# A change to a kernel

A Trainium2 kernel in raw Bass. Each change is traced through the code before it is run; then its result is given, and at the end why.

## The inputs

From the reference program:

~~~python
kernel_name = 'mk_seq_postln_d2_jaxref_r8_7d7fcf'
~~~

The reference program's inputs, by name, type and shape:

~~~text
L0_attn_x: float32 [8, 256, 128]
L0_attn_Wq: float32 [128, 128]
L0_attn_bq: float32 [128]
L0_attn_Wk: float32 [128, 128]
L0_attn_bk: float32 [128]
L0_attn_Wv: float32 [128, 128]
L0_attn_bv: float32 [128]
L0_attn_Wo: float32 [128, 128]
L0_attn_bo: float32 [128]
L0_ffn_Ws: float32 [128, 8]
L0_ffn_bs: float32 [8]
L0_ffn_W1: float32 [8, 128, 512]
L0_ffn_b1: float32 [8, 512]
L0_ffn_W2: float32 [8, 512, 128]
L0_ffn_b2: float32 [8, 128]
L1_attn_Wq: float32 [128, 128]
L1_attn_bq: float32 [128]
L1_attn_Wl: float32 [128, 32]
L1_attn_bl: float32 [32]
L1_attn_Wk: float32 [32, 128]
L1_attn_bk: float32 [128]
L1_attn_Wv: float32 [32, 128]
L1_attn_bv: float32 [128]
L1_attn_Wo: float32 [128, 128]
L1_attn_bo: float32 [128]
L1_ffn_keys: float32 [16, 128]
L1_ffn_w1: float32 [16, 512, 128]
L1_ffn_b1: float32 [16, 512]
L1_ffn_w2: float32 [16, 128, 512]
L1_ffn_b2: float32 [16, 128]
L1_ffn_rw: float32 [16, 128]
L1_ffn_rb: float32 [16]
~~~

## The kernel

This version passes the check below. Parts that the changes do not touch are left out, as marked.

~~~python
from contextlib import ExitStack
import numpy as np
import concourse.bass as bass
from concourse import mybir
F32 = mybir.dt.float32
F16 = mybir.dt.float16
BF16 = mybir.dt.bfloat16
I32 = mybir.dt.int32
ALU = mybir.AluOpType
ACT = mybir.ActivationFunctionType
AX = mybir.AxisListType
P = 128
TOK = 2048
# ... lines 14 to 28 left out
CAP = TOK // E0
TOPK = 4
# ... lines 31 to 33 left out
NJT = [E0 * CAP // P, TOK * TOPK // P]
NPAIR = NJT[1] + E1 - 1
RING, XRING, NEXT = 32, 8, 6
# ... lines 37 to 46 left out
LOW, NROUND, COARSE = 9, 10, 7
# ... lines 48 to 50 left out
def turn_step(t):
    if t < RING:
        return -1 if t == 0 else -((12 - 11 * t) // 16) - (t >= NEXT)
    return min(t - 2, 21 - -(4 + 11 * (t - 31)) // 8)
def copy_step(p):
    return max(0, p + (p >= NEXT // 2))
# ... lines 57 to 60 left out
TURNS = {p: [t for t in range(NJT[1]) if turn_step(t) == p] for p in range(-1, NPAIR + 4)}
COPIES = {p: [q for q in TURNS if TURNS[q] and copy_step(q) == p] for p in range(NPAIR)}
TURN_OF = {t: p for p in TURNS for t in TURNS[p]}
LISTS = {p: [t for t in range(NJT[1]) if list_step(t) == p] for p in range(-1, NPAIR + 4)}
def program(nc, d):
    ctx = ExitStack()
    with ctx:
        def sb(name, shape, dt=F32):
            return ctx.enter_context(nc.sbuf_tensor(name, shape, dt))
        def sem(name):
            return ctx.enter_context(nc.semaphore(name))
# ... lines 72 to 76 left out
        steps_at = sb("steps_at", [P, NROUND, 8])
# ... lines 78 to 154 left out
        risen = sb("risen", [P, 1])
# ... lines 156 to 158 left out
        cand = sb("cand", [P, 2, 8])
# ... lines 160 to 183 left out
        key_bits, low_bits = searched[:, 0, :].bitcast(I32), searched[:, 1, :].bitcast(I32)
        key_high, key_low, key_fine = searched[:, 2, :], searched[:, 3, :], searched[:, 4, :]
# ... lines 186 to 197 left out
        before = sb("before", [P, P], BF16)
# ... lines 199 to 202 left out
        slot_at = sb("slot_at", [P, NJT[1]])
# ... lines 204 to 211 left out
        lom = sb("lom", [P, NJT[1]])
# ... lines 213 to 215 left out
        slot_expert = sb("slot_expert", [P, NJT[1]])
# ... lines 217 to 220 left out
        idx_g = sb("idx_g", [P, NJT[1]], I32)
        idx_s = sb("idx_s", [P, NJT[1]], I32)
        bank = [ctx.enter_context(nc.psum_tensor(f"bank{i}", [P, 512], F32)) for i in range(8)]
# ... lines 224 to 257 left out
        ot_ready = sem("ot_ready")
        bt_done = sem("bt_done")
        rden_ready = sem("rden_ready")
        on_ready = sem("on_ready")
        ox_done = sem("ox_done")
        ox_ready = sem("ox_ready")
        pj_done = sem("pj_done")
        y_ready = sem("y_ready")
        batch_stats = sem("batch_stats")
        var_ready = sem("var_ready")
        rstd_ready = sem("rstd_ready")
        scale_ready = sem("scale_ready")
        neg_ready = sem("neg_ready")
        tail_dve = sem("tail_dve")
        tail_pool = sem("tail_pool")
        turned = sem("turned")
        xt_ready = sem("xt_ready")
        br_ready = sem("br_ready")
        root_ready = sem("root_ready")
        shift_ready = sem("shift_ready")
        join_dve = sem("join_dve")
        join_act = sem("join_act")
        join_turned = sem("join_turned")
        join_xt = sem("join_xt")
        count_ready = sem("count_ready")
        wr_ready = sem("wr_ready")
        ksq_done = sem("ksq_done")
        lg_done = sem("lg_done")
        rstep = sem("rstep")
        lsh_ready = sem("lsh_ready")
        lexp_ready = sem("lexp_ready")
        xsq_ready = sem("xsq_ready")
        prob_ready = sem("prob_ready")
        prob_turned = sem("prob_turned")
# ... lines 292 to 299 stand in the diff
        rank_done = sem("rank_done")
        gate_ready = sem("gate_ready")
        gt_done = sem("gt_done")
        gt_ready = sem("gt_ready")
        gb_done = sem("gb_done")
        w_in = sem("w_in")
        sel_ready = sem("sel_ready")
        rh_done = sem("rh_done")
        nrow_ready = sem("nrow_ready")
        lo_done = sem("lo_done")
        indj_ready = sem("indj_ready")
        ej_done = sem("ej_done")
        first_listed = sem("first_listed")
        pairs_ready = sem("pairs_ready")
        scratch_in = sem("scratch_in")
        xs_in = [sem("xs_in0"), sem("xs_in1")]
        odd_back = sem("odd_back")
        even_back = [sem(f"even_back{i}") for i in range(4)]
        own_back = [sem(f"own_back{i}") for i in range(4)]
# ... lines 319 to 324 stand in the diff
        scattered = [sem(f"scattered{i}") for i in range(4)]
        rank_step = sem("rank_step")
        taken = sem("taken")
        slice_back = [sem(f"slice_back{i}") for i in range(TOPK - 2)]
        end_back = [sem(f"end_back{i}") for i in range(4)]
        slot_open = sem("slot_open")
        tp_done = sem("tp_done")
        xsT_ready = sem("xsT_ready")
        h_done = sem("h_done")
        gelu_done = sem("gelu_done")
        eo_done = sem("eo_done")
        yo_ready = sem("yo_ready")
        gcol_ready = sem("gcol_ready")
        out_done = sem("out_done")
        row_ind = sem("row_ind")
        row_list = sem("row_list")
        row_ready = sem("row_ready")
        fetched = [sem(f"fetched{i}") for i in range(XRING)]
        sent = [sem(f"sent{i}") for i in range(4)]
        row_turned = sem("row_turned")
        rows_in = sem("rows_in")
        own_ready = sem("own_ready")
        pair_h = sem("pair_h")
        pair_gelu = sem("pair_gelu")
        pair_out = sem("pair_out")
        pair_gate = sem("pair_gate")
        pair_added = sem("pair_added")
        slot_clear = sem("slot_clear")
        N_FIRST, N_CONST, N_WEIGHT = 3, 16, 15
        def qk_of(lay, par):
            return (qk, rt1)[par] if lay == 1 else qk
        def st_bank(b, v):
            return bank[(STB + S1B)[v % 4] if last_batch(b) else STB[v % 2]]
        def last_batch(b):
            return isinstance(b, int) and b == NB - 1
        def proj_bank(b, t):
            return bank[2 * b + t if isinstance(b, int) and b < 2 else M5]
        def latent_bank(b):
            return bank[OTB if isinstance(b, int) and b == 1 else M5]
        xs = [d["xs0"], d["xs1"]]
        sums_d = [d["sum00"], d["sum01"], d["sum02"]]
        def wait_for(engine, semaphore, value):
            if not (isinstance(value, int) and value <= 0):
                engine.wait_ge(semaphore, value)
        def slot_steps(step):
            for j in range(FIRST, NJT[0] + LAST):
                step(j, j % 8)
        def pair_tables(engine, regs):
            engine.wait_ge(pairs_ready, 1)
            engine.load(regs, packed[0:1, 0:NWORD])
            return [engine.snap(r, donate=True, min_val=0, max_val=(1 << (4 * NIB)) - 1) for r in regs]
        def pair_expert(engine, regs, p):
            return engine.snap((regs[p // NIB] >> (4 * (p % NIB))) & 15, min_val=0, max_val=E1 - 1)
        def pair_slot(engine, e, p):
            return engine.snap((p - e) & (RING - 1), min_val=0, max_val=RING - 1)
        def turned_by(p):
            return max([0] + [t + 1 for t in TURN_OF if TURN_OF[t] <= p])
        def row_fetched(engine, t):
            engine.wait_ge(fetched[t % XRING], 16 * (t // XRING + 1))
        def landed(engine, kd, q):
            wait_for(engine, scattered[q], 4 * (kd - q) + 16)
        def tail_normalised(engine, lay):
            engine.wait_ge(tail_dve, 3 * (lay + 1))
            engine.wait_ge(tail_pool, 2 * (lay + 1))
# ... lines 389 to 396 stand in the diff
            return 4 * (n // 7) + n % 7 - 3
        def join_by_vector(n):
            return 2 if n in (0, 7) else 0
        def sum_buffer(j):
            e = j // (CAP // P)
            return 2 if e == E0 - 1 else e % 2
        def is_tile(j):
            return 0 <= j < NJT[0]
        block = ctx.enter_context(nc.Block())
        v4 = lambda t: t[:, :, :].rearrange("p t (h x) -> p t h x", x=HD)
        def rope(engine, lay, b, par):
            g = b + NB * lay
            halves = isinstance(b, int) and g == 0
            if not halves:
                engine.wait_ge(qkv_ready, 2 * g + 2)
            n = 2 * P // HD
            cos = ropec[:, :, :].unsqueeze(2).to_broadcast([P, 2, n, HD])
            sin = ropes[:, :, :].unsqueeze(2).to_broadcast([P, 2, n, HD])
            hh = HD // 2
            if not isinstance(b, int) or b > 0:
                engine.wait_ge(aug_ready, g)
            for t in range(2):
                if halves:
                    engine.wait_ge(qkv_ready, t + 1)
                engine.tensor_tensor(v4(rt1)[:, t], v4(qk)[:, t], cos[:, t], ALU.mult).then_inc(rope_step, 1)
                engine.tensor_tensor(v4(rt2)[:, t, :, 0:hh], v4(qk)[:, t, :, hh:HD], sin[:, t, :, 0:hh],
                                        ALU.mult).then_inc(rope_step, 1)
                engine.tensor_tensor(v4(rt2)[:, t, :, hh:HD], v4(qk)[:, t, :, 0:hh], sin[:, t, :, hh:HD],
                                        ALU.mult).then_inc(rope_step, 1)
            engine.wait_ge(rope_step, 7 * g + 6)
            engine.tensor_tensor(rt1[:, :, :], rt1[:, :, :], rt2[:, :, :], ALU.add).then_inc(rope_step, 1)
        def build_aug(engine, lay, b, par):
            g = b + NB * lay
# ... lines 430 to 454 left out
            for t in range(2):
                engine.tensor_tensor(A[:, t, 0:H, 2 * HD:3 * HD], s4[:, t, 0:H, :], A[:, t, 0:H, 0:HD],
                                        ALU.subtract)
                last = engine.tensor_tensor(A[:, t, H:2 * H, HD:2 * HD], s4[:, t, H:2 * H, :],
                                               A[:, t, H:2 * H, 0:HD], ALU.subtract)
            last.then_inc(aug_ready, 1)
        @block.sync
        def _(sp):
# ... lines 463 to 478 left out
            for n, dst in (("tri", tri), ("steps_at", steps_at), ("half_col", half_col), ("from_less", from_less), ("triX", triX), ("triC", triC),
# ... lines 480 to 539 left out
            def choices_in():
                for k in range(TOPK - 1):
                    if k == 0:
                        sp.wait_ge(count_ready, 1)
                    done = sp.value_load(n_slice[0:1, k:k + 1], min_val=16, max_val=4 * NJT[1])
# ... lines 545 to 551 left out
                for q in range(4):
                    sp.wait_ge(sent[q], 4 * NJT[1])
# ... lines 554 to 575 left out
        def _(pool):
# ... lines 577 to 597 left out
            def stream_and_bias(lay):
                nc.gpsimd.tensor_tensor(XB[:, :, :], X[:, :, :], bo[lay][:, :].unsqueeze(1).to_broadcast([P, NT, P]),
                                        ALU.add).then_inc(xb_ready, 1)
            def scale(n):
                t0, t1 = norm_tiles(n)
                pool.wait_ge(var_ready, n + 1)
                nc.gpsimd.tensor_scalar(mv[:, t0:t1, 1], mv[:, t0:t1, 1], EPS, None, ALU.add).then_inc(rstd_ready, 1)
# ... lines 605 to 614 left out
            def tail_normalise(lay):
                scale(7 * lay)
                pool.wait_ge(scale_ready, 7 * lay + 1)
                for c in (1, 2):
                    for t in range(4 * c, 4 * c + 4):
                        last = nc.gpsimd.tensor_scalar(X[:, t, :], Y[:, t, :], mv[:, t, 0:1], rstd[:, t:t + 1],
                                                       ALU.subtract, ALU.mult)
# ... lines 622 to 635 left out
            def pool_slots(j, s):
# ... lines 637 to 643 left out
                if is_tile(j - 4):
# ... lines 645 to 650 left out
                    if 4 <= j - 4 < NJT[0] - 2:
                        nc.gpsimd.indirect_dma_start(sums_d[sum_buffer(j - 4)], to, slot, None,
                                                     compute_op=ALU.add).then_inc(here, 16)
                    else:
                        nc.gpsimd.indirect_dma_start(sums_d[sum_buffer(j - 4)], to, slot, None).then_inc(here, 16)
            def row_gather(t):
# ... lines 657 to 660 left out
                pool.wait_ge(row_ready, t + 1)
# ... lines 662 to 671 left out
            def place_of_each_choice(n):
# ... lines 673 to 677 left out
                for r in range(4):
                    a, sh = r % 2, 1 << r
                    pool.wait_ge(rank_step, 6 * n + r + 1)
                    nc.gpsimd.tensor_tensor(cum[1 - a][:, at, Z:Z + E1], cum[a][:, at, Z:Z + E1],
                                            cum[a][:, at, Z - sh:Z + E1 - sh], ALU.add).then_inc(rank_step, 1)
                pool.wait_ge(rank_step, 6 * n + 5)
                nc.gpsimd.tensor_tensor(dest[:, at, :], cum[0][:, at, Z:Z + E1],
                                        row_base[:, at].unsqueeze(2).to_broadcast([P, m, E1]),
                                        ALU.add).then_inc(rank_step, 1)
# ... lines 687 to 723 left out
            for t in range(NJT[1]):
                row_scatter(t)
                if t + RING < NJT[1]:
                    row_gather(t + RING)
        @block.tensor
        def _(pe):
# ... lines 730 to 1075 left out
            def slot_bank(base, q):
                return bank[base + q % 2][:, 0:P]
            def pe_slots(j, s):
                if j < -1:
                    fill((0, 7, 0, 8, 4)[j - FIRST])
                if is_tile(j + 5):
                    q = (s + 5) % 2
                    pe.wait_ge(ind_ready, j + 6)
                    wait_for(pe, idx_ready, j + 4)
                    nc.tensor.matmul(bank[4 + q][:, 0:P + 1], ind[:, q, :], RH[:, 0:P + 1], start=True,
                                     stop=True).then_inc(list_done, 1)
                if j in (-2, -1):
                    fill((24, 8)[j + 2])
                if is_tile(j):
                    pe.wait_ge(xsT_ready, j + 1)
                    wait_for(pe, gelu_done, j - 1)
                    for f in range(NF):
                        last = nc.tensor.matmul(bank[2 + s % 2][:, P * f:P * f + P], W[:, j // (CAP // P), P * f:P * f + P],
                                                xsT[:, s % 4, :], start=True, stop=True)
                    last.then_inc(h_done, 1)
                if is_tile(j + 2):
                    q = (s + 2) % 4
                    pe.wait_ge(gathered[q], 4 * (j + 2 - q) + 16)
                    wait_for(pe, xsT_ready, j + 1)
                    nc.tensor.transpose(slot_bank(0, q), xg[:, q, 0:P], ident[:, :]).then_inc(tp_done, 1)
                if is_tile(j - 2):
                    q, e = (s - 2) % 4, (j - 2) // (CAP // P)
                    pe.wait_ge(gelu_done, j - 1)
                    wait_for(pe, yo_ready, j - 3)
                    nc.tensor.matmul(slot_bank(6, q), ident[:, e:e + 1].to_broadcast([P, P]), b2[0][:, :],
                                     start=True, stop=False)
                    for f in range(NF):
                        at = slice(W2AT + P * f, W2AT + P * f + P)
                        last = nc.tensor.matmul(slot_bank(6, q), hid[:, q, f, :], W[:, e, at], start=False,
                                                stop=(f == NF - 1))
                    last.then_inc(eo_done, 1)
            def row_list_of(t):
# ... lines 1113 to 1118 stand in the diff
                row_fetched(pe, t)
                p = TURN_OF[t]
                n = t - TURNS[p][0]
                if n == 0 and p > 0:
                    pe.wait_ge(rows_in, turned_by(p - 2))
                nc.tensor.transpose(bank[p % 2][:, P * n:P * n + P], xg[:, t % XRING, 0:P],
                                    ident[:, :]).then_inc(row_turned, 1)
            def pair_first(at, p):
                pe.wait_ge(rows_in, min(p + 1, NJT[1]))
                pe.wait_ge(w1_ready, p + 1)
                if p >= 2:
                    pe.wait_ge(pair_gelu, p - 1)
                for f in range(NF):
                    last = nc.tensor.matmul(bank[2 + p % 2][:, P * f:P * f + P], wc[:, p % 4, P * f:P * f + P],
                                            xsT2[:, bass.ds(at, 1), :], start=True, stop=True)
                last.then_inc(pair_h, 1)
            def pair_second(e, p):
                pe.wait_ge(pair_gelu, p + 1)
                if p >= 2:
                    pe.wait_ge(pair_added, p - 1)
                for f in range(NF):
                    last = nc.tensor.matmul(slot_bank(6, p), hid2[:, p % 4, f, :],
                                            W[:, bass.ds(e, 1), W2AT + P * f:W2AT + P * f + P], start=(f == 0),
                                            stop=(f == NF - 1))
                last.then_inc(pair_out, 1)
            def pair_steps():
                for t in LISTS[-1]:
                    if t == 4:
                        words = pair_tables(pe, pe_words)
                    fill((7, 0, 4, 5, 12, 0)[t])
                    row_list_of(t)
                    if t == 1:
                        fill(10)
                        pair_experts()
# ... lines 1153 to 1158 left out
                for p in range(NPAIR + 2):
# ... lines 1160 to 1168 left out
                    for t in LISTS[p]:
# ... lines 1170 to 1256 left out
        def _(act):
# ... lines 1258 to 1265 left out
            def max_queries(lay, i):
                g = i + NB * lay
                for part in range(2):
# ... lines 1269 to 1272 left out
                    nc.scalar.copy(QT2[:, at, :], half[M5][:, 2 * L * part:2 * L * part + 2 * L])\
                        .then_inc(tq2_ready, 1)
            def out_evac(lay, b):
                act.wait_ge(ox_done, b + NB * lay + 1)
                nc.scalar.copy(oxT[:, :], bank[M7][:, 0:L]).then_inc(ox_ready, 1)
# ... lines 1278 to 1328 left out
            def ot_evac(lay, b, pair):
# ... lines 1330 to 1333 left out
                nc.scalar.copy(OT[:, pair, :, :], bank[OTB][:, :]).then_inc(ot_ready, 1)
# ... lines 1335 to 1340 left out
            def keys_evac(lay, b, par, pair):
# ... lines 1342 to 1345 left out
                nc.scalar.copy(keyT[par][:, 2 * pair:2 * pair + 2, :],
                               half[M6][:, 2 * L * pair:2 * L * pair + 2 * L]).then_inc(kt_ready, 1)
            def front_evac(lay, b, par, t):
# ... lines 1349 to 1356 left out
                nc.scalar.copy(qk_of(lay, par)[:, t, :], proj_bank(b, t)[:, 0:2 * P])
                nc.scalar.copy(vraw[par][:, t, :], proj_bank(b, t)[:, 2 * P:3 * P]).then_inc(qkv_ready, 1)
# ... lines 1359 to 1366 left out
                else:
                    act.wait_ge(shift_ready, n - 3)
                for t in range(4 * (n % 4) + join_by_vector(n), 4 * (n % 4) + 4):
                    last = nc.scalar.activation(X[:, t, :], Y[:, t, :], ACT.Identity, bias=nmr[:, t:t + 1],
                                                scale=rstd[:, t:t + 1])
                last.then_inc(join_act, 1)
            def join_evac(c):
                act.wait_ge(join_turned, c + 1)
                nc.scalar.copy(XT[:, CH * c:CH * c + CH], bank[M7][:, :]).then_inc(join_xt, 1)
            def gates_evac(lay, E):
                for c in range(4):
                    act.wait_ge(gt_done, c + 1)
                    nc.scalar.copy(gateT[0:E, CH * c:CH * c + CH], bank[c][0:E, :]).then_inc(gt_ready, 1)
            def act_slots(j, s):
                if is_tile(j + 2):
                    q = (s + 2) % 4
                    act.wait_ge(tp_done, j + 3)
                    wait_for(act, h_done, j - 1)
                    nc.scalar.copy(xsT[:, q, :], bank[q % 2][:, 0:P]).then_inc(xsT_ready, 1)
                if is_tile(j):
                    q = s % 4
                    act.wait_ge(h_done, j + 1)
                    wait_for(act, eo_done, j - 3)
                    for f in range(NF):
                        last = nc.scalar.activation(hid[:, q, f, :], bank[2 + q % 2][:, P * f:P * f + P],
                                                    ACT.Gelu_apprx_tanh, bias=W[:, j // (CAP // P), WB + f:WB + f + 1])
                    last.then_inc(gelu_done, 1)
                if is_tile(j - 3):
                    q = (s - 3) % 4
                    act.wait_ge(gcol_ready, j - 2)
                    landed(act, j - 7, q)
                    act.wait_ge(eo_done, j - 2)
                    nc.scalar.activation(yo[:, q, :], bank[6 + q % 2][:, 0:P], ACT.Copy,
# ... lines 1400 to 1405 stand in the diff
                if t0 + m > RING:
                    act.wait_ge(pair_h, t0 + m - 1 - RING + E1)
                at = t0 % RING
                nc.scalar.copy(xsT2[:, at:at + m, :], bank[p % 2][:, 0:P * m].rearrange("p (n c) -> p n c", n=m)
                               ).then_inc(rows_in, m)
            act_words = [act.alloc_register(f"act_word{i}") for i in range(NWORD)]
            def expert_copied(e, p):
                if p >= 4:
                    act.wait_ge(pair_gelu, p - 3)
                nc.scalar.copy(wc[:, p % 4, :], W[:, bass.ds(e, 1), 0:W2AT].rearrange("p a f -> p (a f)")
                               ).then_inc(w1_ready, 1)
            def pair_hidden(p):
                act.wait_ge(pair_h, p + 1)
                if p >= 4:
                    act.wait_ge(pair_out, p - 3)
                for f in range(NF):
                    last = nc.scalar.activation(hid2[:, p % 4, f, :], bank[2 + p % 2][:, P * f:P * f + P], ACT.Gelu,
                                                bias=wc[:, p % 4, WB + f:WB + f + 1])
                last.then_inc(pair_gelu, 1)
            def pair_steps():
                words = pair_tables(act, act_words)
                for p in range(3):
                    expert_copied(pair_expert(act, words, p), p)
                for p in range(NPAIR):
# ... lines 1430 to 1447 stand in the diff
                                                        accum_out=less[:, c:c + 1])
                    last.then_inc(less_ready, 1)
            act.wait_ge(zeroed, 2)
            table_for(ACT.Exp)
            for lay in range(2):
                if lay == 0:
                    front_evac(lay, 0, 0, 0)
                    front_evac(lay, 0, 0, 1)
                    front_evac(lay, 1, 1, 0)
                    front_evac(lay, 1, 1, 1)
                    keys_evac(lay, 0, 0, 0)
                    keys_evac(lay, 0, 0, 1)
                else:
                    table_for(ACT.Exp)
                    act.wait_ge(weights_in, 16 * N_WEIGHT)
                    join_normalise(0)
                    join_evac(0)
                    lat_evac(0)
                    front_evac(lay, 0, 0, 0)
                    front_evac(lay, 0, 0, 1)
                    lat_evac(1)
                    join_normalise(1)
                    keys_evac(lay, 0, 0, 0)
                    keys_evac(lay, 0, 0, 1)
                    front_evac(lay, 1, 1, 0)
                    join_normalise(2)
                for i in range(NB):
                    act_iteration(lay, i, i % 2, i > 0, i < NB - 1, i > 1)
                act_last(lay)
                if lay == 1:
                    sums_cleared()
                E = (E0, E1)[lay]
                for n, at in enumerate((slice(0, EARLY), slice(EARLY, NT))):
                    act.wait_ge(lsh_ready, 2 * lay + n + 1)
                    nc.scalar.activation(prob_of[lay][:, at, :], lg[:, at, 0:E], ACT.Exp).then_inc(lexp_ready, 1)
                if lay == 0:
                    act.wait_ge(prob_ready, 2)
                    nc.scalar.copy(gate[:, :, 0:E0], prob_of[0]).then_inc(gate_ready, 1)
# ... lines 1486 to 1502 left out
        def _(dve):
# ... lines 1504 to 1508 left out
            def output_added(lay, b):
                dve.wait_ge(pj_done, b + NB * lay + 1)
                at = slice(2 * b, 2 * b + 2)
                nc.vector.tensor_tensor(Y[:, at, :], bank[M7][:, 0:2 * P].rearrange("p (t c) -> p t c", t=2),
                                        XB[:, at, :], ALU.add).then_inc(y_ready, 1)
# ... lines 1514 to 1518 left out
            def dve_iteration(lay, i, par, front_on, tail_on):
# ... lines 1520 to 1540 left out
                nc.vector.tensor_tensor(aug[par][:, :, 0:H, NROW + 1], mneg[:, :, :], aug[par][:, :, 0:H, NROW],
                                        ALU.subtract).then_inc(m_ready, 1)
# ... lines 1543 to 1583 left out
            def tail_scale(lay, n):
                t0, t1 = norm_tiles(n)
                dve.wait_ge(scale_ready, 7 * lay + n + 1)
                for t in range(t0, 4 if n == 0 else t1):
                    last = nc.vector.tensor_scalar(X[:, t, :], Y[:, t, :], mv[:, t, 0:1], rstd[:, t:t + 1],
                                                   ALU.subtract, ALU.mult)
# ... lines 1590 to 1594 left out
            def tail_before(lay, i, u):
                if i == NB and u == 0:
                    tail_variance(lay, 0)
                    tail_scale(lay, 0)
                    if lay == 1:
                        dve.wait_ge(ksq_done, 1)
                        nc.vector.tensor_tensor(br1[:, :], rb[:, :], bank[M6][:, 0:E1], ALU.subtract).then_inc(br_ready, 1)
# ... lines 1602 to 1605 left out
            def tail_after(lay, i, u):
                if i == NB and u == 11:
# ... lines 1608 to 1611 left out
                    if lay == 1:
                        dve.wait_ge(xsq_ready, 1)
                        step(nc.vector.tensor_reduce(xn2[:, 0:EARLY], xsq[:, 0:EARLY, :], AX.X, ALU.add))
# ... lines 1615 to 1637 left out
                last.then_inc(var_ready, 1)
            def join_normalise(n):
                t0 = 4 * (n % 4)
                if n < 4:
                    dve.wait_ge(scale_ready, join_group(n) + 1)
                for t in range(t0, t0 + join_by_vector(n)):
                    last = nc.vector.tensor_scalar(X[:, t, :], Y[:, t, :], mv[:, t, 0:1], rstd[:, t:t + 1],
                                                   ALU.subtract, ALU.mult)
                last.then_inc(join_dve, 1)
            def bc(ap, m, E):
                return ap.unsqueeze(2).to_broadcast([P, m, E])
            def soft_logits(n):
                at, m = (slice(0, EARLY), slice(EARLY, NT))[n], (EARLY, NT - EARLY)[n]
                lgv = lg[:, at, 0:E0]
                dve.wait_ge(lg_done, n + 1)
                raw = (bank[M5], bank[2])[n][:, 0:m * E0].rearrange("p (t e) -> p t e", e=E0)
                step(nc.vector.tensor_tensor(lgv, raw, bs0[:, :].unsqueeze(1).to_broadcast([P, m, E0]), ALU.add))
                step(nc.vector.tensor_reduce(col[:, at], lgv, AX.X, ALU.max))
                nc.vector.tensor_tensor(lgv, lgv, bc(col[:, at], m, E0), ALU.subtract).then_inc(lsh_ready, 1)
            def soft_scaled(n):
                at, m = (slice(0, EARLY), slice(EARLY, NT))[n], (EARLY, NT - EARLY)[n]
                prv = prob_of[0][:, at, :]
                dve.wait_ge(lexp_ready, n + 1)
                step(nc.vector.tensor_reduce(col2[:, at], prv, AX.X, ALU.add))
                step(nc.vector.reciprocal(col2[:, at], col2[:, at]))
                nc.vector.tensor_tensor(prv, prv, bc(col2[:, at], m, E0), ALU.mult).then_inc(prob_ready, 1)
            def select_first_layer():
                E = E0
                prv = prob_of[0]
                by_e = lambda ap: ap.rearrange("p t e -> p e t")
                step(nc.vector.tensor_scalar(gate[:, :, E], row_base[:, :], float(TOK), None, ALU.add))
                soft_logits(1)
                soft_scaled(1)
# ... lines 1671 to 1690 stand in the diff
                            last = nc.vector.tensor_scalar(passed[c], key, at[:, c:c + 1], 0.0, ALU.is_ge, ALU.add,
                                                           accum_out=cnt[:, c:c + 1])
                    last.then_inc(cnt_ready, 1)
                    if r == 0:
                        step(nc.vector.tensor_scalar(low_bits, prT[:, :].bitcast(I32), (1 << LOW) - 1, None, ALU.bitwise_and))
                    elif r == COARSE - 1:
                        step(nc.vector.tensor_copy(key_low, low_bits))
                    elif not fresh and r + 1 < NROUND:
                        step(nc.vector.tensor_scalar(cand_from[:, :], steps_at[:, r + 1, :], at[:, 7:8], None, ALU.add))
                    dve.wait_ge(count_done, r + 1)
                    step(nc.vector.scalar_tensor_tensor(out=rise[:, 0:7], in0=bank[6 + r % 2][:, 0:7], scalar=float(CAP),
                                                        in1=steps_at[:, r, 0:1].to_broadcast([P, 7]), op0=ALU.is_ge,
                                                        op1=ALU.mult, accum_out=risen[:, 0:1]))
                step(nc.vector.tensor_scalar(found[:, 1:2], cand[:, (NROUND - 1) % 2, 7:8], risen[:, 0:1], None, ALU.add))
                step(nc.vector.tensor_copy(found_bits[:, :], found[:, :]))
                nc.vector.tensor_tensor(thr_wide[:, :].bitcast(I32), found_bits[:, 0:1].to_broadcast([P, P]),
                                        found_bits[:, 1:2].to_broadcast([P, P]), ALU.bitwise_or).then_inc(thr_ready, 1)
                dve.wait_ge(thr_turned, 1)
                tb = bank[4][:, 0:E].unsqueeze(1).to_broadcast([P, NT, E])
                step(nc.vector.tensor_tensor(gtm[:, :, 0:E], prv, tb, ALU.is_gt))
                step(nc.vector.tensor_tensor(eqm[:, :, 0:E], prv, tb, ALU.is_equal))
                with nc.allow_low_precision(reason="counts up to 16"):
                    nc.vector.tensor_reduce(cnt[:, 0:E], by_e(gtm[:, :, 0:E]), AX.X, ALU.add).then_inc(cnt_ready, 1)
                nc.vector.tensor_copy(eqb[:, :, :], eqm[:, :, 0:E]).then_inc(tie_ready, 1)
                dve.wait_ge(count_done, NROUND + 1)
                step(nc.vector.tensor_scalar(need[:, :], bank[6][:, 0:E], -1.0, float(CAP), ALU.mult, ALU.add))
                dve.wait_ge(rank_done, 1)
                rank = bank[7][:, 0:NT * E].rearrange("p (t e) -> p t e", e=E)
                step(nc.vector.tensor_tensor(cmp_[:, :, 0:E], rank, need[:, :].unsqueeze(1).to_broadcast([P, NT, E]),
                                             ALU.is_le))
                step(nc.vector.tensor_tensor(cmp_[:, :, 0:E], cmp_[:, :, 0:E], eqm[:, :, 0:E], ALU.mult))
                step(nc.vector.tensor_tensor(gtm[:, :, 0:E], gtm[:, :, 0:E], cmp_[:, :, 0:E], ALU.add))
                nc.vector.tensor_copy(selz[:, 2:2 + E * NT].rearrange("p (e t) -> p e t", t=NT),
                                      by_e(gtm[:, :, 0:E])).then_inc(sel_ready, 1)
            def choice_tiles(n):
                return (slice(0, EARLY), slice(EARLY, NT))[n], (EARLY, NT - EARLY)[n]
            def choice_scores(n):
# ... lines 1728 to 1731 left out
                step(nc.vector.tensor_tensor(sc, raw, br1[:, :].unsqueeze(1).to_broadcast([P, m, E1]), ALU.add))
                step(nc.vector.tensor_tensor(sc, sc, bc(xn2[:, at], m, E1), ALU.subtract))
# ... lines 1734 to 1736 left out
                nc.vector.tensor_tensor(lg[:, at, :], sc, bc(top8[:, at, 0], m, E1), ALU.subtract).then_inc(lsh_ready, 1)
# ... lines 1738 to 1746 left out
            def select_second_layer():
                dve.wait_ge(xsq_ready, 2)
                step(nc.vector.tensor_reduce(xn2[:, EARLY:NT], xsq[:, EARLY:NT, :], AX.X, ALU.add))
# ... lines 1750 to 1755 left out
                step(nc.vector.tensor_reduce(col2[:, :], gtm[:, :, :], AX.X, ALU.add))
# ... lines 1757 to 1759 left out
            def sums_added(c):
                at = slice(4 * c, 4 * c + 4)
                dve.wait_ge(even_back[c], 16)
                step(nc.vector.tensor_tensor(X[:, at, :], X[:, at, :], Y[:, at, :], ALU.add))
                dve.wait_ge(own_back[c], 16)
                step(nc.vector.tensor_tensor(Y[:, at, :], X[:, at, :], own_sum[:, at, :], ALU.add))
            def layers_joined():
# ... lines 1767 to 1769 left out
                step(nc.vector.tensor_tensor(X[:, :, :], X[:, :, :], sum_of[1], ALU.add))
# ... lines 1771 to 1780 left out
            def choices_summed():
                dve.wait_ge(xs_in[1], 48)
                for k in range(2):
                    dve.wait_ge(slice_back[k], 64)
                    for c in range(4):
                        at = slice(4 * c, 4 * c + 4)
                        last = nc.vector.tensor_tensor(X[:, at, :], X[:, at, :], slice_of[k][:, at, :], ALU.add)
                    step(last)
                for c in range(4):
                    at = slice(4 * c, 4 * c + 4)
                    dve.wait_ge(gb_done, c + 1)
                    last = nc.vector.tensor_tensor(X[:, at, :], bank[c][:, :].rearrange("p (t c) -> p t c", c=P),
                                                   X[:, at, :], ALU.add)
                step(last)
                for c in range(4):
                    at = slice(4 * c, 4 * c + 4)
                    dve.wait_ge(even_back[c], 32)
                    last = nc.vector.tensor_tensor(X[:, at, :], X[:, at, :], slice_of[2][:, at, :], ALU.add)
                step(last)
                for c in range(4):
                    at = slice(4 * c, 4 * c + 4)
                    dve.wait_ge(end_back[c], 16)
                    step(nc.vector.tensor_tensor(Y[:, at, :], X[:, at, :], slice_of[TOPK - 1][:, at, :], ALU.add))
# ... lines 1804 to 1814 left out
            def count_tiles():
                for k in range(TOPK - 1):
                    n = E1 - TOPK + k
                    last = nc.vector.tensor_scalar(n_below[:, k, n:NPAIR], at_pair[:, n:NPAIR], n + 0.5, None,
                                                   ALU.is_le, ALU.add, accum_out=n_tiles[:, k:k + 1])
                step(last)
                n = slice(0, TOPK - 1)
                step(nc.vector.tensor_scalar(n_slice[:, n], n_tiles[:, n], 3.0, None, ALU.add))
                step(nc.vector.tensor_scalar(n_slice[:, n], n_slice[:, n], 508, None, ALU.bitwise_and))
                nc.vector.tensor_scalar(n_slice[:, n], n_slice[:, n], 4.0, None, ALU.mult).then_inc(count_ready, 1)
            def slot_table(lay):
                J, w = NJT[lay], (P, 2 * P)[lay]
# ... lines 1827 to 1833 left out
                if lay == 0:
                    nc.vector.tensor_tensor(lom[:, 0:J], lo[:, 0:1].to_broadcast([P, J]), tile_at[:, 0:J],
                                            ALU.subtract).then_inc(first_listed, 1)
                    dve.wait_ge(first_listed, 1)
                    return
                step(nc.vector.tensor_tensor(lom[:, 0:J], lo[:, 0:1].to_broadcast([P, J]), tile_at[:, 0:J], ALU.subtract))
                row_indicator(0)
                row_indicator(1)
                row_listed(0)
                step(nc.vector.tensor_scalar(lo_tile[:, :], lo[:, :], float(TOK * TOPK - 1), None, ALU.min))
                step(nc.vector.tensor_scalar(lo_tile[:, :], lo_tile[:, :], TOK * TOPK - P, None, ALU.bitwise_and))
                step(nc.vector.tensor_tensor(first_pair[:, :], lo_tile[:, :], expert_at[:, :], ALU.add))
                nc.vector.tensor_scalar(indj[:, :], tile_at[:, :], first_pair[:, 0:1], None, ALU.is_ge).then_inc(indj_ready, 1)
                row_indicator(2)
                row_listed(1)
                row_indicator(3)
                dve.wait_ge(ej_done, 1)
                step(nc.vector.tensor_copy(at_pair, bank[6][:, P:P + NPK]))
                step(nc.vector.tensor_tensor(weighted.rearrange("p (w i) -> p w i", i=NIB),
                                             at_pair.rearrange("p (w i) -> p w i", i=NIB),
                                             nibble[:, :].unsqueeze(1).to_broadcast([P, NWORD, NIB]), ALU.mult))
                with nc.allow_low_precision(reason="whole numbers under 2 to the 24th"):
                    nc.vector.tensor_reduce(packed[:, 0:NWORD], weighted.rearrange("p (w i) -> p w i", i=NIB), AX.X,
                                            ALU.add).then_inc(pairs_ready, 1)
                row_listed(2)
                row_indicator(4)
                row_listed(3)
                row_indicator(5)
                row_listed(4)
                row_listed(5)
            def row_indicator(t):
                if t >= 4:
                    dve.wait_ge(row_list, t - 3)
                nc.vector.tensor_scalar(ind[:, t % 4, :], slot_in[:, :], lom[:, t:t + 1], None, ALU.is_ge).then_inc(row_ind, 1)
            def row_listed(t):
                q = t % 2
                dve.wait_ge(row_list, t + 1)
# ... lines 1871 to 1881 stand in the diff
                                               in1=xg[:, t % XRING, P:P + 2 * E1].rearrange("p (a e) -> p a e", a=2),
                                               op0=ALU.is_equal, op1=ALU.mult).then_inc(own_ready, 1)
                if t % 8 < 7:
                    return
                dve.wait_ge(own_ready, t + 1)
                group = owned[:, t % RING - 7:t % RING + 1, 1, :]
                with nc.allow_low_precision(reason="one row number and zeros"):
                    nc.vector.tensor_reduce(idx_s[:, t - 7:t + 1], group, AX.X, ALU.add)
            def slot_cleared(t):
                dve.wait_ge(sent[t % 4], 16 * ((t - RING) // 4 + 1))
                nc.vector.memset(yo2[:, t % RING, :], 0.0).then_inc(slot_clear, 1)
            dve_words = [dve.alloc_register(f"dve_word{i}") for i in range(NWORD)]
            def pair_gated(e, s, p):
                every = rt[:, :]
                dve.wait_ge(own_ready, min(p + 1, NJT[1]))
                nc.vector.tensor_copy(gcol[:, p % 8:p % 8 + 1], every[:, bass.ds(s * (2 * E1) + e, 1)]).then_inc(pair_gate, 1)
            def pair_sum(s, p):
                dve.wait_ge(pair_gate, p + 1)
                if p == 0:
                    dve.wait_ge(zeroed, 3)
                else:
                    dve.wait_ge(pair_added, p)
                if p >= RING:
                    dve.wait_ge(slot_clear, min(p + 1, NJT[1]) - RING)
                dve.wait_ge(pair_out, p + 1)
                at = yo2[:, bass.ds(s, 1), :]
                nc.vector.scalar_tensor_tensor(out=at, in0=bank[6 + p % 2][:, 0:P].unsqueeze(1), scalar=gcol[:, p % 8:p % 8 + 1],
                                               in1=at, op0=ALU.mult, op1=ALU.add).then_inc(pair_added, 1)
            def pair_steps():
                words = pair_tables(dve, dve_words)
                for t in LISTS[0] + LISTS[1]:
                    row_indicator(t)
                for t in TURNS[-1]:
                    row_owned(t)
                for p in range(NPAIR + 2):
                    for t in LISTS[p]:
                        row_listed(t)
                    for t in LISTS[p + 2]:
# ... lines 1920 to 1922 left out
                    if RING <= p + 1 < NJT[1]:
# ... lines 1924 to 1931 left out
            def dve_slots(j, s):
                if is_tile(j + 4):
                    q = s % 2
                    dve.wait_ge(list_done, j + 5)
                    nc.vector.tensor_scalar(hit[:, q, 0:P], bank[4 + q][:, 0:P], slot_at[:, j + 4:j + 5],
                                            bank[4 + q][:, P:P + 1], ALU.is_le, ALU.add,
                                            accum_out=tok[:, q, :]).then_inc(lstep, 1)
                    dve.wait_ge(lstep, j + 5)
# ... lines 1940 to 1961 left out
            def bias_split(at, done):
                bias_next(nc.vector.tensor_copy(bpart[0][:, at], braw[:, at]), done + 1)
                bias_next(nc.vector.tensor_tensor(brest[:, at], braw[:, at], bpart[0][:, at], ALU.subtract), done + 2)
                bias_next(nc.vector.tensor_copy(bpart[1][:, at], brest[:, at]), done + 3)
                bias_next(nc.vector.tensor_tensor(bpart[2][:, at], brest[:, at], bpart[1][:, at], ALU.subtract), done + 4)
                bias_next(nc.vector.tensor_scalar(brest[:, at], bpart[0][:, at], ident[0:3, 0:1], None, ALU.mult), done + 5)
                for r in range(1, 3):
                    out = bsplit[0:3, :] if r == 2 else brest
                    bias_next(nc.vector.scalar_tensor_tensor(out=out[:, at], in0=bpart[r][:, at], scalar=ident[0:3, r:r + 1],
                                                             in1=brest[:, at], op0=ALU.mult, op1=ALU.add), done + 5 + r)
# ... lines 1972 to 1976 left out
            for lay in range(2):
# ... lines 1978 to 1985 left out
                if lay == 0:
# ... lines 1987 to 1990 left out
                    nc.vector.scalar_tensor_tensor(out=wr1[:, :], in0=keysT[:, :], scalar=2.0, in1=rwT[:, :],
                                                   op0=ALU.mult, op1=ALU.add).then_inc(wr_ready, 1)
# ... lines 1993 to 2005 left out
def shape_constants():
# ... lines 2007 to 2010 left out
    size = np.array([float(1 << (LOW + 3 * (COARSE - 1 - r))) if r < COARSE else float(1 << (3 * (NROUND - 1 - r)))
                     for r in range(NROUND)])
    times, less = np.array([1, 2, 3, 4, 5, 6, 7, 0]), np.array([0, 0, 0, 0, 1, 1, 1, 0])
    between = np.where(np.arange(NROUND) < COARSE, 0.5 * (1 << LOW), 0.5)
# ... lines 2015 to 2022 left out
    return {
# ... lines 2024 to 2027 left out
        "c_slot_at": wide(P * np.arange(NJT[1])) + np.arange(P, dtype=np.float32)[:, None],
# ... lines 2029 to 2090 left out
~~~

## The check

Each version is built for the chip and then run in the instruction-level simulator with its race detector on. The run must end, and the outputs must be finite and agree with the reference within bounds. A version can fail by a data race, a semaphore race, a deadlock, NaN or inf, wrong values, a read of memory that it has not written, or a refusal by the build. The simulator fills memory that was never written with NaN and refuses most reads of bytes that still belong to an earlier tile.

## Change 1, to the kernel above

~~~diff
--- before.py
+++ after.py
@@ -292,8 +292,7 @@
         thr_ready = sem("thr_ready")
         thr_turned = sem("thr_turned")
         cnt_ready = sem("cnt_ready")
-        key_ready = sem("key_ready")
-        cand_ready = sem("cand_ready")
+        round_open = sem("round_open")
         less_ready = sem("less_ready")
         count_done = sem("count_done")
         tie_ready = sem("tie_ready")
@@ -319,6 +318,7 @@
         ind_ready = sem("ind_ready")
         list_done = sem("list_done")
         lstep = sem("lstep")
+        expert_known = sem("expert_known")
         idx_ready = sem("idx_ready")
         w1_ready = sem("w1_ready")
         gathered = [sem(f"gathered{i}") for i in range(4)]
@@ -389,8 +389,6 @@
         def norm_tiles(n):
             m = n % 7
             return ((0, EARLY), (12, 14), (14, 16))[m] if m < 3 else (4 * (m - 3), 4 * (m - 3) + 4)
-        def cands_before(r):
-            return r if r < COARSE else r - 1
         def join_group(n):
             return 7 * (n // 4) + 3 + n % 4
         def join_before(n):
@@ -1113,6 +1111,8 @@
                 pe.wait_ge(row_ind, t + 1)
                 if t >= 2:
                     pe.wait_ge(row_ready, t - 1)
+                if t >= NEXT + 2:
+                    pe.wait_ge(expert_known, t - NEXT - 1)
                 nc.tensor.matmul(bank[4 + t % 2][:, 0:2 * P + 2], ind[:, t % 4, :], RH[:, :], start=True,
                                  stop=True).then_inc(row_list, 1)
             def row_turn(t):
@@ -1400,6 +1400,9 @@
                                          scale=gcol[:, (s - 3) % 8:(s - 3) % 8 + 1]).then_inc(yo_ready, 1)
             def sums_cleared():
                 nc.scalar.copy(yo2[:, :, :], zero[:, 0:P].unsqueeze(1).to_broadcast([P, RING, P])).then_inc(zeroed, 1)
+            def expert_kept(t):
+                act.wait_ge(row_list, t + 1)
+                nc.scalar.copy(slot_expert[:, t:t + 1], bank[4 + t % 2][:, 2 * P + 1:2 * P + 2]).then_inc(expert_known, 1)
             def rows_copied(p):
                 t0, m = TURNS[p][0], len(TURNS[p])
                 act.wait_ge(row_turned, t0 + m)
@@ -1430,18 +1433,17 @@
                     for q in COPIES[p]:
                         rows_copied(q)
                     pair_hidden(p)
+                    for t in LISTS[p]:
+                        expert_kept(t)
                     if p + 3 < NPAIR:
                         expert_copied(pair_expert(act, words, p + 3), p + 3)
             def table_for(func):
                 nc.scalar.activation(warm[:, 0:1], ones[:, 0:1], func)
             def keys_signed():
                 for r in range(NROUND):
-                    if r in (0, COARSE):
-                        act.wait_ge(key_ready, 1 + (r > 0))
-                        key, at = (key_high, key_fine)[r > 0], steps_at[:, r, :]
-                    else:
-                        act.wait_ge(cand_ready, cands_before(r))
-                        at = cand[:, r % 2, :]
+                    act.wait_ge(round_open, r + 1)
+                    key = key_high if r < COARSE else key_fine
+                    at = steps_at[:, r, :] if r in (0, COARSE) else cand[:, r % 2, :]
                     with nc.allow_low_precision(reason="differences of counts up to 128"):
                         for c in range(3):
                             last = nc.scalar.activation(signs[c], key, ACT.Sign, bias=at[:, 4 + c:5 + c], scale=-1.0,
@@ -1671,20 +1673,20 @@
                 dve.wait_ge(prob_turned, 1)
                 step(nc.vector.tensor_copy(prT[:, :], bank[4][:, 0:P]))
                 step(nc.vector.tensor_scalar(key_bits, prT[:, :].bitcast(I32), -(1 << LOW), None, ALU.bitwise_and))
-                nc.vector.tensor_copy(key_high, key_bits).then_inc(key_ready, 1)
-                dve.wait_ge(key_ready, 1)
+                nc.vector.tensor_copy(key_high, key_bits).then_inc(round_open, 1)
+                dve.wait_ge(round_open, 1)
                 for r in range(NROUND):
                     fresh = r in (0, COARSE)
                     at = steps_at[:, r, :] if fresh else cand[:, r % 2, :]
                     if r == COARSE:
                         step(nc.vector.tensor_scalar(found[:, 0:1], cand[:, (r - 1) % 2, 7:8], risen[:, 0:1], None, ALU.add))
                         nc.vector.scalar_tensor_tensor(out=key_fine, in0=key_high, scalar=found[:, 0:1], in1=key_low,
-                                                       op0=ALU.subtract, op1=ALU.add).then_inc(key_ready, 1)
-                        dve.wait_ge(key_ready, 2)
+                                                       op0=ALU.subtract, op1=ALU.add).then_inc(round_open, 1)
+                        dve.wait_ge(round_open, r + 1)
                     elif not fresh:
                         base = steps_at[:, r, :] if r - 1 in (0, COARSE) else cand_from[:, :]
-                        nc.vector.tensor_scalar(at, base, risen[:, 0:1], None, ALU.add).then_inc(cand_ready, 1)
-                        dve.wait_ge(cand_ready, cands_before(r))
+                        nc.vector.tensor_scalar(at, base, risen[:, 0:1], None, ALU.add).then_inc(round_open, 1)
+                        dve.wait_ge(round_open, r + 1)
                     key = key_high if r < COARSE else key_fine
                     with nc.allow_low_precision(reason="counts up to 128"):
                         for c in range(4):
@@ -1871,11 +1873,14 @@
                 nc.vector.tensor_scalar(hit[:, q, :], bank[4 + q][:, 0:2 * P], slot_at[:, t:t + 1],
                                         bank[4 + q][:, 2 * P:2 * P + 1], ALU.is_le, ALU.add,
                                         accum_out=tok[:, q, :]).then_inc(lstep, 1)
-                nc.vector.tensor_copy(slot_expert[:, t:t + 1], bank[4 + q][:, 2 * P + 1:2 * P + 2]).then_inc(lstep, 1)
-                dve.wait_ge(lstep, NJT[0] + 2 * t + 2)
+                if t < NEXT:
+                    nc.vector.tensor_copy(slot_expert[:, t:t + 1], bank[4 + q][:, 2 * P + 1:2 * P + 2]).then_inc(lstep, 1)
+                dve.wait_ge(lstep, NJT[0] + t + 1 + min(t + 1, NEXT))
                 nc.vector.tensor_copy(idx_g[:, t:t + 1], tok[:, q, :]).then_inc(row_ready, 1)
             def row_owned(t):
                 at = owned[:, t % RING, :, :]
+                if t >= NEXT:
+                    dve.wait_ge(expert_known, t - NEXT + 1)
                 row_fetched(dve, t)
                 nc.vector.scalar_tensor_tensor(out=at, in0=tile_at[:, 0:E1].unsqueeze(1).to_broadcast([P, 2, E1]),
                                                scalar=slot_expert[:, t:t + 1],
~~~

### Trace

1. The hunks in order.
- Hunk 1: `key_ready` and `cand_ready` give way to one semaphore, `round_open`.
- Hunk 2: new semaphore `expert_known`.
- Hunk 3: `cands_before` is removed.
- Hunk 4: PE `row_list_of(t)` waits `expert_known >= t - NEXT - 1` for t >= 8, before its matmul into `bank[4 + t % 2]`.
- Hunk 5: new ACT function `expert_kept(t)`: waits `row_list`, copies column 257 of `bank[4 + t % 2]` into `slot_expert[:, t]`, increments `expert_known`.
- Hunk 6: ACT `pair_steps` calls `expert_kept(t)` for t in `LISTS[p]`, after `pair_hidden(p)`; `keys_signed` waits `round_open >= r + 1`.
- Hunk 7: DVE's search loop increments and waits on `round_open`.
- Hunk 8: DVE `row_listed` copies `slot_expert` only for t < 6, with a new `lstep` count; `row_owned` waits `expert_known >= t - NEXT + 1` for t >= 6.

2. `round_open`, count. DVE increments once at the `key_high` copy (value 1) and waits for 1. Round 0 is fresh and is not COARSE, so it adds nothing. Rounds 1 to 6 each add one at the write of `at`, giving 2 to 7, and wait `r + 1`. Round 7 adds one at the `key_fine` write, giving 8. Rounds 8 and 9 give 9 and 10. Each wait `r + 1` equals the value just reached. ACT waits for the same numbers: 1 in round 0, 8 in round 7, 10 in round 9. The counts agree.

3. `round_open`, can a wait be met by the wrong increment? There is one producer, DVE, and it waits on each increment before it goes on, so the value moves in strict steps. DVE reaches the increment of round r + 1 only past `dve.wait_ge(count_done, r + 1)`. ACT's operands: round 0 reads `key_high` (increment 1); rounds 1 to 6 read `cand[:, r % 2, :]` (increment r + 1) and `key_high`; round 7 reads `key_fine` (increment 8); rounds 8 and 9 read `cand` and `key_fine`, both covered by value 9 or 10. The old code also set `key` only in rounds 0 and 7 and kept it, so the operands are the same. `select_first_layer` is the first-layer search; its call is left out, and the absolute counts of the old semaphores show that it runs once. Closed.

4. `lstep` count. For t < 6 each `row_listed` adds two, so the value after t is NJT[0] + 2(t + 1); the formula gives t + 1 + t + 1. At t = 5: +12. For t >= 6 each adds one: t = 6 gives +13, and the formula gives 7 + 6 = 13. At t = 63: 12 + 58 = 70, and the formula gives 64 + 6 = 70. The `idx_g` copy still waits for `tok`.

5. Which t reach `expert_kept`? `list_step` is left out. PE's `fill((7, 0, 4, 5, 12, 0)[t])` over `LISTS[-1]` has six entries, and DVE's `slot_table` lists rows 0 to 5 by hand, so `LISTS[-1]` is 0 to 5 and NEXT = 6 fits. ACT's loop runs p over `range(NPAIR)`, so it starts at t = 6. If t rises with p, `expert_known` after row t is t - 5. `row_owned(t)` waits t - 5: row 6 needs 1, row 63 needs 58. That orders the ACT write of `slot_expert[:, t]` before the DVE read as scalar. PE and DVE loop to NPAIR + 2 while ACT stops at NPAIR; rows stop at 63 and NPAIR is 63 + E1, and `turn_step(63)` is min(61, 21 + 45) = 61, so a row listed before its turn falls inside ACT's range. Every column 0 to 63 of `slot_expert` has a writer.

6. Reuse of banks 4 and 5 by PE. The matmul of row t overwrites the bank of row t - 2. DVE's reads of row t - 2 are closed by `row_ready >= t - 1`, which follows the `lstep` wait. ACT's read of row t - 2 is closed by `expert_known >= t - 7`: t = 8 waits for 1, the copy of row 6; t = 63 waits for 56, the copy of row 61. Rows 6 and 7 overwrite rows 4 and 5, which ACT never reads. The write-after-read is closed on both engines.

7. Operand legality. ScalarE may read PSUM; the operand is one fp32 column at index 257 of 512, and the output is fp32 in SBUF. Its neighbours on ACT, `pair_hidden` and `expert_copied`, touch banks 2 and 3, `hid2`, `wc` and `W`, none of which the new copy reads or writes.

8. Two readers of one bank. For t >= 6, ACT runs `act.wait_ge(row_list, t + 1)` and then reads `bank[4 + t % 2][:, 2 * P + 1:2 * P + 2]`. DVE runs `dve.wait_ge(row_list, t + 1)` and then reads `bank[4 + q][:, 0:2 * P]` and `bank[4 + q][:, 2 * P:2 * P + 1]`, q = t % 2. For t = 6 both read bank 4, all 128 partitions, released by the same increment to 7. The Trainium skill, "PSUM — Partial Sum Buffer", states that two engines on one bank and quadrant at once collide, ScalarE read against VectorE read included, even at disjoint columns. Does any line order the two?

9. DVE after ACT? `row_listed(t)` has no wait on `expert_known`. `row_owned(t)` has one, but it follows `row_fetched(t)`, which needs the gather, which waits `row_ready >= t + 1` from `row_listed(t)` itself; it must come later in DVE's order. An earlier `row_owned(u)`, u < t, covers only ACT's copy of row u. Not ordered this way.

10. ACT after DVE? `expert_kept` does not wait on `lstep` or `row_ready`. Indirect paths: ACT's step p waits `row_turned` in `rows_copied`, `pair_h >= p + 1` in `pair_hidden`. For t = 6, ACT has seen `pairs_ready`, which DVE raises before `row_listed(2)`. `turn_step` gives -1 for t = 0, 0 for t = 1, 1 for t = 2, 2 for t = 3 and 4, 3 for t = 5 and 6 (54/16 rounds to 4, less 1), so row 6 is turned at step 3. Its turn needs list, index copy and gather first, so it is listed earlier. The rows that ACT has seen turned by then are lower rows, and they do not imply `row_listed(6)`. `pair_h >= p + 1` implies PE instructions before `pair_first(p)`; PE's waits on `row_ready` reach t - 1 at most until row t + 1 and later are issued, and `row_ready >= t + 1` is first awaited at row t + 2, which itself waits on ACT's copy of row t. So that path cannot order DVE first. The order inside PE's loop, lines 1160 to 1168, is left out. No printed line orders the two reads of the bank.

11. Deadlock. PE at row t needs ACT's copy of row t - 2, made in ACT's step list_step(t - 2) after `pair_hidden` of that step. If t - 2 lies in the same step p, ACT needs `pair_h >= p + 1` and `row_list >= t - 1`; this holds when `pair_first(p)` precedes the `LISTS[p]` loop, which the printed line 1169 late in the body suggests, with the deciding lines left out. DVE's `row_owned(t)` needs ACT's step list_step(t), which depends on earlier PE steps. No cycle follows from the printed lines.

12. Weighing. The semaphore merge, the `lstep` count and the PE reuse of the banks close. What stays open is the unordered pair of step 8: ACT and DVE read bank 4 or 5 under the same release, first at row 6 and then for every row to 63. The missing order is a property of the code on every schedule; a deadlock is only possible through unseen lines. The remaining doubt is whether a read against a read is reported, and the skill page counts it as a collision. The forecast is a PSUM bank conflict on bank 4 at row 6.

Verdict before the run: it fails with a data race (chance of passing: 30 in 100).

### Result

The version failed with a data race.

~~~text
PsumBankConflict: PSUM bank conflict (core 0): Activation READ(bank4) and the earlier DVE READ(bank4) both use PSUM bank 4, partitions 0-31, and nothing orders them: the earlier instruction is DVE instruction #885 and engine Activation is only synchronized with DVE instructions through #881.
Prior Instruction I-15342 : DVE TensorScalarPtr wait:S[row_list]>=7 out=[dt.bfloat16@hit_set:[[512, 128], [1, 256]], dt.float32@tok_set:[[2, 128], [1, 1]]] in=[dt.float32@bank4_set:[[512, 128], [1, 256]], dt.float32@slot_at_set+6:[[64, 128], [1, 1]], dt.float32@bank4_set+256:[[512, 128], [1, 1]]] op0=AluOpType.is_le reverse0=False op1=AluOpType.add reverse1=False apply_transpose=False is_tensor_scalar_addr=False is_scalar_tensor_tensor=False is_tensor_tensor_scan=False negate_second_output=False  update:S[lstep]++1
Current Instruction I-12082 : ACT TensorCopy wait:S[row_list]>=7 out=[dt.float32@slot_expert_set+6:[[64, 128], [1, 1]]] in=[dt.float32@bank4_set+257:[[512, 128], [1, 1]]]  update:S[expert_known]++1
~~~

## Trying a fix

Steps 8 and 10 found this: Activation's I-12082 and DVE's I-15342, both released by `row_list` >= 7, read bank 4 unordered. Activation knows DVE through #881, not #885. `expert_kept` must wait for DVE's `hit` increment of `lstep`; the same line serves every row from 6 to 63.

~~~diff
--- before.py
+++ after.py
@@ -1402,5 +1402,5 @@
                 nc.scalar.copy(yo2[:, :, :], zero[:, 0:P].unsqueeze(1).to_broadcast([P, RING, P])).then_inc(zeroed, 1)
             def expert_kept(t):
-                act.wait_ge(row_list, t + 1)
+                act.wait_ge(lstep, NJT[0] + t + 1 + NEXT)
                 nc.scalar.copy(slot_expert[:, t:t + 1], bank[4 + t % 2][:, 2 * P + 1:2 * P + 2]).then_inc(expert_known, 1)
             def rows_copied(p):
~~~

For row 6 the `hit` instruction raises `lstep` to NJT[0] + 13, the value now awaited; DVE itself waited for `row_list`, so the matmul stays ordered before the copy. Each next `lstep` increment follows DVE's own wait. The new risk is a cycle, because Activation now waits for DVE's listing within step p; that listing likely needs only earlier pair steps, though the loop bodies are partly left out. Chance of passing: 80 in 100.

The patched version passed the check.

The run confirms that Activation's wait on `lstep` orders the two reads and that no deadlock follows in the simulator; the patched version was not run on a chip. The patch cures the fault and keeps the `slot_expert` copy on Activation. It puts that copy after the `hit` read, whose missing order against it was the fault, and `expert_copied`, queued behind, waits too. The forecast on a cycle was partly a guess at left-out lines, as it said.

## Why change 1 failed

The rule comes from the Trainium skill, "PSUM — Partial Sum Buffer": two engines on one bank and quadrant at once collide, read against read and at disjoint columns too. Before the change both reads stood on DVE, so only one engine read the bank after PE's matmul, and `row_ready` held PE off until they were done.

On a chip (not run), where the two reads overlap, that page gives a collision error with status 1004 and mostly wrong data for colliding readers.

The trace in hindsight. Step 8 decided it; steps 9 and 10 excluded an order.

Step 9 has one false statement: in `row_owned` the wait on `expert_known` stands before `row_fetched(t)`, not after it. Its conclusion holds, since `row_owned(t)` as a whole must come after `row_listed(t)` in DVE's order.

Steps 3, 5, 10 and 11 rested on left-out lines; `slot_expert_set+6` fits row 6 as ScalarE's first. The result settles that read against read is reported. The patched version, one wait apart, ends without the deadlock of step 11.

To carry over. When a PSUM access moves to another engine while the first engine still accesses the same bank and quadrant, check that one access is ordered after the other's completion, directly or through other waits; a shared wait on the matmul leaves both free to read together, and different columns do not separate them.
